# A change to a kernel

A Trainium2 kernel in raw Bass. Each change is traced through the code before it is run; then its result is given, and at the end why.

## The inputs

From the reference program:

~~~python
kernel_name = 'mk_gnn_preln_d2_gnn_r8_1a0f18'
~~~

The reference program's inputs, by name, type and shape:

~~~text
x: float32 [12500, 128]
src: int32 [212500]
dst: int32 [212500]
edge_type_2: int32 [212500]
L0_gnn_W_data: float32 [128, 128]
L0_gnn_b_data: float32 [128]
L0_gnn_W_control: float32 [128, 128]
L0_gnn_b_control: float32 [128]
L0_gnn_W_self: float32 [128, 128]
L0_gnn_b_self: float32 [128]
~~~

## The kernel

This version passes the check below. Parts that the changes do not touch are left out, as marked.

~~~python
from contextlib import ExitStack
import concourse.bass as bass
from concourse import mybir
P = 128
CHUNKS = 8
GROUP = CHUNKS * P
RING = 4
EARLY = 4
WINDOW = 80
NODE_BLOCKS = 4
# ... lines 11 to 22 stand in the diff
QUAD = 4
# ... lines 24 to 28 left out
PARTS = 2
STEP_BLOCKS = 14
# ... lines 31 to 37 stand in the diff
LEAD_TILES = 3
# ... lines 39 to 42 left out
XIN = 3
# ... lines 44 to 47 left out
HOPS = 2
# ... lines 49 to 60 left out
        self.engine, self.semaphore, self.done = engine, semaphore, 0
# ... lines 62 to 65 left out
def gnn_kernel(nc, x, src, dst, edge_type, w_data, b_data, w_control, b_control, w_self, b_self, out):
# ... lines 67 to 69 left out
    real_blocks = -(-n_nodes // P)
    whole = n_nodes // P
    tail = n_nodes - whole * P
    total = -(-real_blocks // NODE_BLOCKS)
    padded = total * BATCH
    pairs = real_blocks // PAIR
# ... lines 76 to 124 left out
        rest = steps_per_hop - lead_steps[k]
# ... lines 126 to 136 left out
        for slot, s in sorted(wanted):
# ... lines 138 to 142 left out
    events = [spread_out(cuts[0])] + [spread_out(hop_wanted(k)) for k in range(1, HOPS + 1)]
# ... lines 144 to 147 left out
    turn_of = {place: r for r, place in enumerate(turns)}
# ... lines 149 to 164 left out
    def quads_of_slot(i):
# ... lines 166 to 173 stand in the diff
    edge_pairs = nc.dram_tensor("edge_pairs", (pair_chunks * P, 2), F32, kind="Internal").ap()
    base_dram = nc.dram_tensor("base_dram", (1, groups), I32, kind="Internal").ap()
    ends_dram = nc.dram_tensor("ends_dram", (2, chunks), F32, kind="Internal").ap()
    with ExitStack() as ctx:
        def sbuf(name, shape, dtype=F32):
            return ctx.enter_context(nc.sbuf_tensor(name, [P, *shape], dtype))
        def semaphore(name):
            return ctx.enter_context(nc.semaphore(name))
        def semaphores(name, n):
# ... lines 183 to 190 stand in the diff
        reload_words = RELOAD_BLOCKS * P
        with nc.sbuf_tensor("big", [P, table_words], F32) as big, nc.sbuf_tensor("stage", [P, STAGE_WORDS], F32) as stage:
            pass
        table_parts = sbuf("table_parts", [real_blocks, PARTS, P], F32R)
# ... lines 195 to 197 left out
        def region(size, dtype=F32, start=None):
            first = cursor[0] if start is None else start
            cursor[0] = first + size
            if first < table_words:
                assert first + size <= table_words
                view = big[:, first:first + size]
            else:
                assert first + size <= table_words + STAGE_WORDS
                view = stage[:, first - table_words:first + size - table_words]
            return view if dtype == F32 else view.bitcast(dtype)
# ... lines 208 to 214 left out
        raw_src, raw_type, raw_dst = (region(chunks, I32) for _ in range(3))
        src_f, type_f, dst_f = (region(chunks) for _ in range(3))
# ... lines 217 to 233 left out
        cell_rows = [region(2 * P).rearrange("p (e n) -> p e n", n=2) for _ in range(2)]
        degrees = [region(KEPT) for _ in range(2)]
# ... lines 236 to 253 stand in the diff
        batch_skew = sbuf("batch_skew", [NODE_BLOCKS])
        batch_squares = sbuf("batch_squares", [NODE_BLOCKS])
# ... lines 256 to 262 stand in the diff
        numbers_before = sbuf("numbers_before", [1])
# ... lines 264 to 270 left out
        checks = sbuf("checks", [8])
# ... lines 272 to 283 stand in the diff
        turned = bank("turned_bank", 1)[:, 0, :]
        count_up = bank("count_up", 1)[:, 0, :]
# ... lines 286 to 290 left out
        x_in = semaphores("x_in", LOADS)
        src_in = semaphore("src_in")
        type_in = semaphore("type_in")
        dst_in = semaphore("dst_in")
# ... lines 295 to 309 left out
        pool_step = semaphore("pool_step")
        h_ready = semaphore("h_ready")
# ... lines 312 to 317 stand in the diff
        message_stored = semaphores("message_stored", MESSAGES)
        sources_ready = semaphore("sources_ready")
        dst_ready = semaphore("dst_ready")
# ... lines 321 to 356 left out
        own_rows_in = semaphores("own_rows_in", 2)
# ... lines 358 to 360 left out
        fresh_made = semaphore("fresh_made")
# ... lines 362 to 365 left out
        fresh_ready = semaphore("fresh_ready")
        scaled_ready = semaphore("scaled_ready")
# ... lines 368 to 374 stand in the diff
        rest_landed = semaphores("rest_landed", HOPS + 1)
# ... lines 376 to 382 left out
        stores = HOPS * total
        def in_blocks(ap, n=NODE_BLOCKS):
            return ap.rearrange("p (b f) -> p b f", b=n)
        def over_features(ap, n):
            return ap[:, 0:n].unsqueeze(2).to_broadcast([P, n, P])
        def held(s):
            return min(NODE_BLOCKS, real_blocks - s * NODE_BLOCKS)
        def counting(n, columns):
            return count_up[:, 0:columns].unsqueeze(1).to_broadcast([P, n, columns])
        def of_batch(table, s):
# ... lines 393 to 400 stand in the diff
                    return k * total + n, s
            return None
# ... lines 403 to 407 left out
        def slots_of(k):
            return groups if k == 0 else hop_groups
        def step_number(k, step):
            return (k - 1) * steps_per_hop + step
        def steps_at(k, i):
            if i >= slots_of(k) and k < HOPS:
                first = (i - slots_of(k)) * LEAD_AT_ONCE
                return [step_number(k + 1, j) for j in range(first, min(first + LEAD_AT_ONCE, lead_steps[k + 1]))]
            if 0 < k and i < hop_groups:
                return [step_number(k, j) for j in range(step_end(k, i - 1), step_end(k, i))]
            return []
# ... lines 419 to 442 left out
        LAST = 6
# ... lines 444 to 489 left out
        def _(sp):
# ... lines 491 to 508 left out
            sp.wait_ge(padded_x, 1)
# ... lines 510 to 519 stand in the diff
                    edges(raw_src, src, src_in)
# ... lines 521 to 537 left out
            def load_nodes(n, k, s, before, own):
# ... lines 539 to 544 left out
                if k == 0:
# ... lines 546 to 553 left out
                    if n >= 2:
                        sp.wait_ge(fresh_made, n - 1)
                    blocks = held(s)
                    sp.dma_start(in_blocks(own_in[:, n % 2, 0:blocks * P], blocks), by_block[:, first:first + blocks, :]
                                 ).then_inc(own_rows_in[n % 2], 16)
# ... lines 559 to 570 stand in the diff
                sp.dma_start(out[first * P:end * P, :].rearrange("(b p) f -> p b f", p=P),
                             in_blocks(scaled[:, n % 2, 0:(end - first) * P], end - first)).then_inc(out_stored[n % 2], 16)
                if s == total - 1:
                    sp.dma_start(out[whole * P:n_nodes, :], scaled[0:tail, n % 2, (whole - first) * P:(whole - first + 1) * P]
                                 ).then_inc(out_stored[n % 2], 16)
            def out_all():
                for parity in range(2):
                    of_out = [n for n in range(stores, events_all) if n % 2 == parity]
                    extra = (events_all - 1) % 2 == parity
                    sp.wait_ge(out_stored[parity], 16 * (len(of_out) + extra))
# ... lines 581 to 583 left out
            with sp.If(flag > 0):
                sp.wait_ge(own_ready, pairs)
                sp.dma_start(by_block, in_blocks(x_all, real_blocks)).then_inc(own_stored, 16)
                sp.wait_ge(own_stored, 16)
# ... lines 588 to 594 stand in the diff
                def store_strip(tile):
                    sp.wait_ge(strip_kept, CELLS * (tile + 1))
                    sp.dma_start(strips[tile], count_strips[tile % 2]).then_inc(strips_stored[tile % 2], 16)
                def load_counts(number):
                    _, _, tile, piece = step_at(number)
                    place = number % COUNT_RING
                    if number >= COUNT_RING:
                        sp.wait_ge(strip_cast, number - COUNT_RING + 1)
                    sp.dma_start(counts_ring[place], strips[tile][:, piece * STEP_BLOCKS:(piece + 1) * STEP_BLOCKS, :]
                                 ).then_inc(counts_in[place], 16)
# ... lines 605 to 617 stand in the diff
                        if number + COUNT_RING < HOPS * steps_per_hop:
                            load_counts(number + COUNT_RING)
                def load_event(k, n, s):
                    load_nodes(n, k, s, event_of[k - 1][s] if k else None, False)
                for k in range(HOPS + 1):
                    for i in range(slots_of(k) + LAST):
                        if k == 0:
# ... lines 625 to 627 left out
                            if i == groups:
                                for parity in range(2):
# ... lines 630 to 649 stand in the diff
                sp.nop()
        @block.gpsimd
        def _(pool):
            pool.memset(one[:, :], 1.0).then_inc(filled, 1)
            pool.memset(one_short[:, :], 1.0).then_inc(filled, 1)
# ... lines 655 to 659 left out
            pool.memset(all_twos[:, :], 2.0).then_inc(lines_made, 1)
            pool.memset(numbers_before[:, :], 0.0).then_inc(lines_made, 1)
            pool.memset(before_cell[:, :, :], 2.0).then_inc(lines_made, 1)
# ... lines 663 to 665 left out
            pool.memset(xin[:, :, :], 0.0).then_inc(filled, 1)
            pool.memset(sums[:, :, :], 0.0).then_inc(filled, 1)
            for row, values in ((lowest_row, lowest), (highest_row, highest)):
                first = 0
                for g in range(1, groups + 1):
                    if g == groups or values[g] != values[first]:
                        last = pool.memset(row[0:1, first:g], float(values[first]))
# ... lines 673 to 690 stand in the diff
                    chunk = group * CHUNKS + c
                    pool.indirect_dma_start(
                        out=rows[:, o % RING, c, :], out_offset=None, in_=tables[k],
                        in_offset=bass.IndirectOffsetOnAxis(ap=index[:, chunk:chunk + 1], axis=0)).then_inc(rows_landed[o % RING], 16)
            for i in range(MESSAGES):
                pool.wait_ge(message_stored[i], 16 * count_of(pairs, MESSAGES, i))
# ... lines 697 to 701 left out
            with pool.If(flag > 0):
                for o in range(EARLY):
                    pool.wait_ge(rows_landed[o], landed_by[o])
# ... lines 705 to 712 stand in the diff
                        pool.wait_ge(prepared, 1)
# ... lines 714 to 719 left out
            with pool.Else():
# ... lines 721 to 729 left out
                for o in range(EARLY, n_places):
                    k, group = places[o]
                    for s in range(DENSE_BATCHES):
                        if fetch_slot[s] == o:
# ... lines 734 to 741 stand in the diff
        @block.scalar
        def _(act):
# ... lines 744 to 747 left out
            def root(n):
                blocks = blocks_of_load(n)
                act.wait_ge(variance_ready, n + 1)
                act.activation(spread[:, blocks], spread[:, blocks], ACT.Sqrt).then_inc(spread_ready, 1)
            def normalise(into, values, scales, biases, n):
                for b in range(n):
                    last = act.activation(into[:, b * P:(b + 1) * P], values[:, b * P:(b + 1) * P], ACT.Relu,
                                          bias=biases[:, b:b + 1], scale=scales[:, b:b + 1])
                return last
            def make_h(i):
                if i >= 2:
                    act.wait_ge(h_turned, i - 1)
                normalise(normed[i % 2], x_all[:, i * PAIR_NODES:(i + 1) * PAIR_NODES], rstd[:, i * PAIR:(i + 1) * PAIR],
                          shift[:, i * PAIR:(i + 1) * PAIR], PAIR).then_inc(h_ready, 1)
            def copy_h(i):
                if i >= 2:
# ... lines 764 to 769 stand in the diff
            for i in range(pairs):
                if i + 1 < pairs:
                    if load_of_pair(i + 1) > load_of_pair(i):
# ... lines 773 to 790 stand in the diff
                for k in range(HOPS + 1):
                    if k:
                        act.wait_ge(index_halved, 1)
# ... lines 794 to 801 stand in the diff
                    tile, w = divmod(nth, CELLS)
# ... lines 803 to 808 left out
                def cast_counts(number):
                    place = number % COUNT_RING
                    act.wait_ge(counts_in[place], 16 * (number // COUNT_RING + 1))
# ... lines 812 to 814 left out
                def part_high(r, piece):
                    first = piece * RELOAD_BLOCKS
                    act.wait_ge(reload_in[r % RELOAD_RING], 16 * (r // RELOAD_RING + 1))
                    act.copy(table_parts[:, first:first + RELOAD_BLOCKS, 0, :], in_blocks(reloaded[r % RELOAD_RING], RELOAD_BLOCKS)
                             ).then_inc(reload_high, 1)
                for k in range(HOPS + 1):
                    for i in range(slots_of(k) + LAST):
# ... lines 822 to 825 left out
                        if k == 1:
# ... lines 827 to 834 stand in the diff
        @block.tensor
        def _(pe):
# ... lines 837 to 881 left out
                last = pe.transpose(edge_bank[0:1, n * P:(n + 1) * P], worst[:, n:n + 1], identity[:, :])
# ... lines 883 to 895 stand in the diff
# ... lines 896 to 903 left out
            def turn_sums(r, s, columns, read):
                if r:
                    pe.wait_ge(fresh_made, read)
# ... lines 907 to 1016 left out
        def _(dve):
# ... lines 1018 to 1045 left out
            def vary_load(n):
                blocks = blocks_of_load(n)
                dve.wait_ge(x_measured, n + 1)
                variances(bn[:, blocks, :], means[:, blocks], skew[:, blocks], squares[:, blocks], spread[:, blocks], variance_ready, done)
            def scale_load(n):
                blocks = blocks_of_load(n)
                dve.wait_ge(spread_ready, n + 1)
                done(dve.reciprocal(rstd[:, blocks], spread[:, blocks]))
                dve.scalar_tensor_tensor(out=shift[:, blocks], in0=means[:, blocks], scalar=-0.5, in1=rstd[:, blocks],
# ... lines 1055 to 1067 stand in the diff
                done(dve.tensor_reduce(group_min[0:tiles, :], by_chunk.rearrange("k (g c) -> k g c", c=CHUNKS), AX_X, ALU.min))
# ... lines 1069 to 1075 left out
            dve.wait_ge(weights_turned, 1)
# ... lines 1077 to 1082 stand in the diff
                    measure_blocks(b, b + 1)
                if load_measured(i):
                    vary_load(load_measured(i))
                if i == EDGE_STEP:
                    dve.wait_ge(dst_ready, 1)
# ... lines 1088 to 1092 left out
                if n is not None:
                    columns = slice(tiles_of_round(n)[0] * P, (tiles_of_round(n)[-1] + 1) * P)
# ... lines 1095 to 1100 stand in the diff
            by_group = local[:, :].rearrange("p (g c) -> p g c", c=CHUNKS)
# ... lines 1102 to 1134 left out
            done(dve.tensor_tensor(pair_tile[:, :, 0], scratch[0], scratch[1], ALU.add))
# ... lines 1136 to 1141 stand in the diff
            finish_done = finish_chain.then_wait
            def take_degrees(s, placed):
                blocks = held(s)
# ... lines 1145 to 1148 left out
                degree = small[:, 0:blocks]
# ... lines 1150 to 1172 stand in the diff
                else:
                    dve.wait_ge(tile_read, turn)
                if k == 0:
# ... lines 1176 to 1185 stand in the diff
                    variances(statistics, batch_means[:, 0:blocks], batch_skew[:, 0:blocks], batch_squares[:, 0:blocks],
# ... lines 1187 to 1189 left out
                    dve.scalar_tensor_tensor(out=batch_shift[:, 0:blocks], in0=batch_means[:, 0:blocks], scalar=-0.5,
                                             in1=batch_rstd[:, 0, 0:blocks], op0=ALU.mult, op1=ALU.mult).then_inc(batch_norm, 1)
                    finish_done(dve.tensor_tensor(factors, batch_rstd[:, 1, 0:blocks], linked[:, 0:blocks], ALU.mult))
# ... lines 1193 to 1213 stand in the diff
                                  table_parts[:, first:first + blocks, 0, :].bitcast(F32), ALU.subtract).then_inc(ready, 1)
            flag = dve.value_load(uneven[0:1, 0:1], min_val=0, max_val=1)
            with dve.If(flag > 0):
# ... lines 1217 to 1221 left out
                for k in range(HOPS + 1):
# ... lines 1223 to 1248 left out
                    if k == 0:
                        dve.tensor_single_scalar(index[:, :], index[:, :], 1, ALU.logical_shift_right).then_inc(index_halved, 1)
# ... lines 1251 to 1257 stand in the diff
                dve.memset(degrees[0][0:1, :], 0.0)
                done(dve.memset(degrees[1][0:1, :], 0.0))
                def make_hot(o):
                    slot, group = o % RING, places[o][1]
                    if o >= RING:
                        dve.wait_ge(summed, o - RING + 1)
                    dve.tensor_tensor(hot[:, slot, :, :], counting(CHUNKS, WINDOW),
                                      local[:, group * CHUNKS:(group + 1) * CHUNKS].unsqueeze(2).to_broadcast([P, CHUNKS, WINDOW]),
                                      ALU.is_equal).then_inc(hot_ready, 1)
# ... lines 1267 to 1328 left out
                def read_tile(k, tile):
                    nth = (k - 1) * DENSE_TILES + tile
                    q, b = divmod(tile, NODE_BLOCKS)
                    if b == 0:
# ... lines 1333 to 1342 stand in the diff
                    for i in range(slots_of(k) + LAST):
# ... lines 1344 to 1366 left out
                        leaving = event_at(k, i - 3)
                        if leaving:
# ... lines 1369 to 1371 left out
                            if is_dense(k, s):
# ... lines 1373 to 1379 stand in the diff
                            take_cells(batch_of_slot(cells_turn_slot, i - 1))
# ... lines 1381 to 1397 left out
~~~

## The check

Each version is built for the chip and then run in the instruction-level simulator with its race detector on. The run must end, and the outputs must be finite and agree with the reference within bounds. A version can fail by a data race, a semaphore race, a deadlock, NaN or inf, wrong values, a read of memory that it has not written, or a refusal by the build. The simulator fills memory that was never written with NaN and refuses most reads of bytes that still belong to an earlier tile.

## Change 1, to the kernel above

~~~diff
--- before.py
+++ after.py
@@ -11,12 +11,15 @@
 BATCH = NODE_BLOCKS * P
 PAIR = 2
 PAIR_NODES = PAIR * P
-MESSAGES = 6
+MESSAGES = 5
+RESTS = 4
+EXACT = 3
 KINDS = 3
 LOADS = 5
 EDGE_STEP = 30
 MEASURED = 3
 EDGE_LOADS = (3, 6, 9)
+SOURCE_STEPS = (6, 9, 12, 15, 19, 23)
 TILES_AT_ONCE = 4
 CELL = 4
 CELLS = P // CELL
@@ -31,7 +34,7 @@
 COUNT_RING = 7
 STRIP_RING = 3
 RELOAD_BLOCKS = 7
-RELOAD_RING = 3
+RELOAD_RING = 2
 RELOADS_AT_ONCE = 3
 STAGE_WORDS = 11264
 DENSE_SLOTS = 80
@@ -166,8 +169,10 @@
         return range(quads_before(i), quads_before(i + 1))
     def slot_of_quad(quad):
         return next(i for i in range(groups) if quads_before(i + 1) > quad)
-    typed_table = nc.dram_tensor("typed_table", (2 * real_blocks * P, P), F32, kind="Internal").ap()
-    tables = [typed_table] + [nc.dram_tensor(f"hop_table{n}", (padded, P), F32, kind="Internal").ap() for n in range(HOPS)]
+    row_parts = EXACT * P
+    typed_table = nc.dram_tensor("typed_table", (2 * real_blocks * P, row_parts), BF16, kind="Internal").ap()
+    tables = [typed_table] + [nc.dram_tensor(f"hop_table{n}", (padded, row_parts), BF16, kind="Internal").ap() for n in range(HOPS)]
+    hop_values = nc.dram_tensor("hop_values", (padded, P), F32, kind="Internal").ap()
     own_rows = nc.dram_tensor("own_rows", (real_blocks * P, P), F32, kind="Internal").ap()
     resid = nc.dram_tensor("resid", (padded, P), F32, kind="Internal").ap()
     strips = nc.dram_tensor("strips", (DENSE_TILES, P, real_blocks, P), U8, kind="Internal").ap()
@@ -183,8 +188,8 @@
             return [semaphore(f"{name}{i}") for i in range(n)]
         index = sbuf("index", [chunks], I32)
         local = sbuf("local", [chunks], I16)
-        rows = sbuf("rows", [RING, CHUNKS, P])
-        hot = sbuf("hot", [RING, CHUNKS, WINDOW])
+        rows = sbuf("rows", [RING, CHUNKS, row_parts], BF16)
+        hot = sbuf("hot", [RING, CHUNKS, WINDOW], BF16)
         sums = sbuf("sums", [2, KEPT])
         table_words = real_blocks * PARTS * P
         piece_words = STEP_BLOCKS * P
@@ -236,18 +241,21 @@
         counts_ring = [region(piece_words // 4, U8, start=table_words + STRIP_RING * piece_words + n * piece_words // 4)
                        .rearrange("p (b n) -> p b n", b=STEP_BLOCKS) for n in range(COUNT_RING)]
         reloaded = [region(reload_words) for _ in range(RELOAD_RING)]
+        split_words = NODE_BLOCKS * row_parts // 2
+        late_split = region(split_words, BF16).rearrange("p (b f) -> p b f", b=NODE_BLOCKS)
         all_sums = region(real_blocks * P, start=0)
         all_degrees = region(real_blocks * P)
-        fresh = sbuf("fresh", [BATCH])
         scaled = sbuf("scaled", [2, BATCH])
         xin = sbuf("xin", [XIN, BATCH])
         own_in = sbuf("own_in", [2, BATCH])
         chunk_ends = own_in[:, 0, 0:2 * P].rearrange("p (a c) -> p a c", a=2)
+        early_split = (own_in[:, :, :].rearrange("p n f -> p (n f)")[:, 0:split_words].bitcast(BF16)
+                       .rearrange("p (b f) -> p b f", b=NODE_BLOCKS))
         one = sbuf("one", [1])
         one_short = sbuf("one_short", [2], BF16)
         identity = sbuf("identity", [P])
-        before_cell = sbuf("before_cell", [NODE_BLOCKS, P])
-        all_twos = sbuf("all_twos", [P])
+        before_cell = sbuf("before_cell", [NODE_BLOCKS, P], BF16)
+        all_twos = sbuf("all_twos", [P], BF16)
         cell_line = sbuf("cell_line", [P])
         batch_bn = sbuf("batch_bn", [NODE_BLOCKS, 6])
         batch_means = sbuf("batch_means", [NODE_BLOCKS])
@@ -256,7 +264,7 @@
         batch_spread = sbuf("batch_spread", [2, NODE_BLOCKS])
         batch_rstd = sbuf("batch_rstd", [2, NODE_BLOCKS])
         batch_shift = sbuf("batch_shift", [NODE_BLOCKS])
-        batch_degree = sbuf("batch_degree", [NODE_BLOCKS])
+        batch_degree = sbuf("batch_degree", [NODE_BLOCKS], BF16)
         linked = sbuf("linked", [NODE_BLOCKS])
         inv = sbuf("inv", [total * NODE_BLOCKS])
         inv_third = sbuf("inv_third", [total * NODE_BLOCKS])
@@ -272,12 +280,20 @@
         uneven = sbuf("uneven", [1], I32)
         ring_index = sbuf("ring_index", [CHUNKS], I32)
         window = sbuf("window", [CHUNKS])
-        flat = rows[:, :].rearrange("p s c f -> p (s c f)")
+        flat = rows[:, :].rearrange("p s c f -> p (s c f)").bitcast(F32)
+        hot_flat = hot[:, :].rearrange("p s c f -> p (s c f)")
         normed = [flat[:, n * PAIR_NODES:(n + 1) * PAIR_NODES] for n in range(2)]
         normed_t = [flat[:, (2 + n) * PAIR_NODES:(3 + n) * PAIR_NODES] for n in range(2)]
-        messages = [flat[:, 4 * PAIR_NODES + n * PAIR * 2 * P:4 * PAIR_NODES + (n + 1) * PAIR * 2 * P]
-                    .rearrange("p (b f) -> p b f", b=PAIR) for n in range(MESSAGES)]
-        wide_hot = hot[:, :].rearrange("p s c f -> p (s c f)")[:, 0:GROUP].rearrange("p (c f) -> p c f", c=CHUNKS)
+        message_words = PAIR * 2 * row_parts // 2
+        messages = [flat[:, 4 * PAIR_NODES + n * message_words:4 * PAIR_NODES + (n + 1) * message_words].bitcast(BF16)
+                    .rearrange("p (b t n f) -> p b t n f", b=PAIR, t=2, n=EXACT) for n in range(MESSAGES)]
+        rest_words = PAIR * 2 * P
+        rests_at = 4 * PAIR_NODES + MESSAGES * message_words
+        rests = [flat[:, rests_at + n * rest_words:rests_at + (n + 1) * rest_words] for n in range(2)]
+        rests += [hot_flat.bitcast(F32)[:, n * rest_words:(n + 1) * rest_words] for n in range(2)]
+        rests = [rest.rearrange("p (b t f) -> p b t f", b=PAIR, t=2) for rest in rests]
+        assert rests_at + 2 * rest_words <= RING * CHUNKS * row_parts // 2 and len(rests) == RESTS
+        wide_hot = hot_flat[:, 0:GROUP].rearrange("p (c f) -> p c f", c=CHUNKS)
         def bank(name, n):
             return ctx.enter_context(nc.psum_tensor(name, [P, n, 512], F32))
         sums_bank = bank("sums_bank", 2)
@@ -312,6 +328,10 @@
         h_turned = semaphore("h_turned")
         h_copied = semaphore("h_copied")
         typed_summed = semaphore("typed_summed")
+        message_made = semaphore("message_made")
+        message_high = semaphore("message_high")
+        message_rest = semaphore("message_rest")
+        message_middle = semaphore("message_middle")
         message_ready = semaphore("message_ready")
         own_ready = semaphore("own_ready")
         own_stored = semaphore("own_stored")
@@ -368,7 +388,12 @@
         high_ready = semaphore("high_ready")
         low_ready = semaphore("low_ready")
         resid_ready = semaphore("resid_ready")
-        table_stored = semaphores("table_stored", 2)
+        split_high = semaphore("split_high")
+        split_rest = semaphore("split_rest")
+        split_middle = semaphore("split_middle")
+        split_ready = semaphore("split_ready")
+        table_stored = semaphore("table_stored")
+        values_stored = semaphores("values_stored", 2)
         resid_stored = semaphores("resid_stored", XIN)
         out_stored = semaphores("out_stored", 2)
         rest_index = semaphore("rest_index")
@@ -393,8 +418,10 @@
             return table[s * BATCH:(s + 1) * BATCH, :].rearrange("(b p) f -> p b f", p=P)
         def count_of(n, ring, place):
             return (n - place + ring - 1) // ring if n > place else 0
-        def table_need(k):
-            return [16 * count_of(k * total, 2, parity) for parity in range(2)]
+        def values_need(n):
+            return 16 * (count_of(n + 1, 2, n % 2) - count_of(total, 2, n % 2))
+        def split_of(k, general):
+            return early_split if k == 0 and not general else late_split
         def event_at(k, slot):
             for n, (at, s) in enumerate(events[k]):
                 if at == slot:
@@ -510,10 +537,11 @@
             for n in range(LOADS):
                 nodes(n)
             both_types = typed_table.rearrange("(b p k) f -> p b (k f)", p=P, k=2)
+            whole_messages = [message.rearrange("p b t n f -> p b (t n f)") for message in messages]
             by_block = own_rows.rearrange("(b p) f -> p b f", p=P)
             for i in range(pairs):
                 sp.wait_ge(message_ready, i + 1)
-                sp.dma_start(both_types[:, i * PAIR:(i + 1) * PAIR, :], messages[i % MESSAGES]
+                sp.dma_start(both_types[:, i * PAIR:(i + 1) * PAIR, :], whole_messages[i % MESSAGES]
                              ).then_inc(message_stored[i % MESSAGES], 16)
                 if i == EDGE_LOADS[0]:
                     sp.wait_ge(padded_edges, 3)
@@ -559,12 +587,15 @@
                 else:
                     sp.wait_ge(resid_stored[before % XIN], 16 * count_of(before + 1, XIN, before % XIN))
                     sp.dma_start(in_blocks(xin[:, place, :]), of_batch(resid, s)).then_inc(xin_in[place], 16)
-            def store_nodes(n, k, s):
+            def store_nodes(n, k, s, general):
                 if k < HOPS:
-                    sp.wait_ge(scaled_ready, n + 1)
-                    sp.dma_start(of_batch(tables[k + 1], s), in_blocks(scaled[:, n % 2, :])).then_inc(table_stored[n % 2], 16)
                     sp.wait_ge(resid_ready, n + 1)
                     sp.dma_start(of_batch(resid, s), in_blocks(xin[:, n % XIN, :])).then_inc(resid_stored[n % XIN], 16)
+                    if k == 1 and not general:
+                        sp.wait_ge(scaled_ready, n + 1)
+                        sp.dma_start(of_batch(hop_values, s), in_blocks(scaled[:, n % 2, :])).then_inc(values_stored[n % 2], 16)
+                    sp.wait_ge(split_ready, n + 1)
+                    sp.dma_start(of_batch(tables[k + 1], s), split_of(k, general)).then_inc(table_stored, 16)
                     return
                 first, end = s * NODE_BLOCKS, min((s + 1) * NODE_BLOCKS, whole)
                 sp.wait_ge(scaled_ready, n + 1)
@@ -588,7 +619,7 @@
                 for k in range(HOPS + 1):
                     for s in range(total):
                         load_nodes(k * total + s, k, s, (k - 1) * total + s, True)
-                        store_nodes(k * total + s, k, s)
+                        store_nodes(k * total + s, k, s, True)
                 out_all()
                 sp.nop()
             with sp.Else():
@@ -605,13 +636,13 @@
                 def reload(r, piece):
                     for s in reload_batches(piece):
                         n = event_of[1][s]
-                        sp.wait_ge(table_stored[n % 2], 16 * count_of(n + 1, 2, n % 2))
+                        sp.wait_ge(values_stored[n % 2], values_need(n))
                     sp.wait_ge(strip_used, last_step_with(piece) + 1)
                     if r >= RELOAD_RING:
                         sp.wait_ge(reload_low, r - RELOAD_RING + 1)
                     first = piece * RELOAD_BLOCKS
                     sp.dma_start(in_blocks(reloaded[r % RELOAD_RING], RELOAD_BLOCKS),
-                                 tables[2][first * P:(first + RELOAD_BLOCKS) * P, :].rearrange("(b p) f -> p b f", p=P)
+                                 hop_values[first * P:(first + RELOAD_BLOCKS) * P, :].rearrange("(b p) f -> p b f", p=P)
                                  ).then_inc(reload_in[r % RELOAD_RING], 16)
                 def load_counts_behind(numbers):
                     for number in numbers:
@@ -630,20 +661,21 @@
                                     sp.wait_ge(strips_stored[parity], 16 * (DENSE_TILES // 2))
                                 for number in range(COUNT_RING):
                                     load_counts(number)
+                        leaving = event_at(k, i - 4)
+                        if leaving:
+                            store_nodes(leaving[0], k, leaving[1], False)
                         if i < slots_of(k):
                             load_counts_behind(steps_at(k, i))
                         if k == 1:
                             for r, piece in reloads_of_slot(i):
                                 reload(r, piece)
-                        coming, leaving = event_at(k, i + 2), event_at(k, i - 4)
+                        coming = event_at(k, i + 2)
                         if i == 0:
                             for slot in range(2):
                                 if event_at(k, slot):
                                     load_event(k, *event_at(k, slot))
-                        if leaving:
-                            store_nodes(leaving[0], k, leaving[1])
-                            if leaving == event_at(k, events[k][-1][0]):
-                                load_counts_behind(number for at in range(slots_of(k), slots_of(k) + LAST) for number in steps_at(k, at))
+                        if leaving and leaving == event_at(k, events[k][-1][0]):
+                            load_counts_behind(number for at in range(slots_of(k), slots_of(k) + LAST) for number in steps_at(k, at))
                         if coming:
                             load_event(k, *coming)
                 out_all()
@@ -673,18 +705,31 @@
                         first = g
                 last.then_inc(limits_made, 1)
             arrivals = 16 * (1 + (full_rows > 0) + (odd_edges > 0))
-            pool.wait_ge(src_in, arrivals)
-            pool.tensor_copy(src_f, raw_src).then_inc(pool_step, 1)
-            pool.wait_ge(type_in, arrivals)
-            pool.tensor_copy(type_f, raw_type).then_inc(pool_step, 1)
-            pool.wait_ge(dst_in, arrivals)
-            pool.tensor_copy(dst_f, raw_dst).then_inc(dst_ready, 1)
-            pool.wait_ge(pool_step, 2)
-            pool.tensor_scalar(type_f, type_f, 0.0, None, ALU.is_equal).then_inc(pool_step, 1)
-            pool.wait_ge(pool_step, 3)
-            pool.tensor_tensor(type_f, type_f, src_f, ALU.add).then_inc(pool_step, 1)
-            pool.wait_ge(pool_step, 4)
-            pool.tensor_tensor(type_f, type_f, src_f, ALU.add).then_inc(sources_ready, 1)
+            def source_step(n):
+                if n == 0:
+                    pool.wait_ge(src_in, arrivals)
+                    pool.tensor_copy(src_f, raw_src).then_inc(pool_step, 1)
+                elif n == 1:
+                    pool.wait_ge(type_in, arrivals)
+                    pool.tensor_copy(type_f, raw_type).then_inc(pool_step, 1)
+                elif n == 2:
+                    pool.wait_ge(dst_in, arrivals)
+                    pool.tensor_copy(dst_f, raw_dst).then_inc(dst_ready, 1)
+                elif n == 3:
+                    pool.wait_ge(pool_step, 2)
+                    pool.tensor_scalar(type_f, type_f, 0.0, None, ALU.is_equal).then_inc(pool_step, 1)
+                elif n == 4:
+                    pool.wait_ge(pool_step, 3)
+                    pool.tensor_tensor(type_f, type_f, src_f, ALU.add).then_inc(pool_step, 1)
+                elif n == 5:
+                    pool.wait_ge(pool_step, 4)
+                    pool.tensor_tensor(type_f, type_f, src_f, ALU.add).then_inc(sources_ready, 1)
+            for i in range(pairs):
+                pool.wait_ge(message_middle, i + 1)
+                message = messages[i % MESSAGES]
+                pool.tensor_tensor(message[:, :, :, 2, :], rests[i % RESTS], message[:, :, :, 1, :], ALU.subtract).then_inc(message_ready, 1)
+                if i in SOURCE_STEPS:
+                    source_step(SOURCE_STEPS.index(i))
             def gather(o):
                 k, group = places[o]
                 for c in range(size_of(group)):
@@ -705,8 +750,7 @@
                 for k in range(HOPS + 1):
                     if k:
                         pool.wait_ge(index_halved, 1)
-                        for parity in range(2):
-                            pool.wait_ge(table_stored[parity], table_need(k)[parity])
+                        pool.wait_ge(table_stored, 16 * k * total)
                     with pool.Fori(0, groups) as g:
                         uses = g + (k * groups + 1)
                         pool.compute_val(uses)
@@ -734,8 +778,7 @@
                             gather_cells(s)
                     if k and o == first_of[k]:
                         pool.wait_ge(index_halved, len(halvings))
-                        for parity in range(2):
-                            pool.wait_ge(table_stored[parity], table_need(k)[parity])
+                        pool.wait_ge(table_stored, 16 * k * total)
                     pool.wait_ge(summed, o - RING + 1)
                     gather(o)
                 pool.nop()
@@ -764,6 +807,14 @@
                     act.wait_ge(typed_summed, i - 1)
                 act.wait_ge(h_turned, i + 1)
                 act.copy(normed_t[i % 2], pair_turned[i % 2]).then_inc(h_copied, 1)
+            def take_high(i):
+                act.wait_ge(message_made, i + 1)
+                if i >= MESSAGES:
+                    act.wait_ge(message_stored[i % MESSAGES], 16 * (i // MESSAGES))
+                act.copy(messages[i % MESSAGES][:, :, :, 0, :], rests[i % RESTS]).then_inc(message_high, 1)
+            def take_middle(i):
+                act.wait_ge(message_rest, i + 1)
+                act.copy(messages[i % MESSAGES][:, :, :, 1, :], rests[i % RESTS]).then_inc(message_middle, 1)
             root(0)
             act.wait_ge(norm_ready, 1)
             make_h(0)
@@ -773,18 +824,32 @@
                         act.wait_ge(norm_ready, load_of_pair(i + 1) + 1)
                     make_h(i + 1)
                 copy_h(i)
+                if i >= 1:
+                    take_high(i - 1)
+                if i >= 2:
+                    take_middle(i - 2)
                 if load_measured(i - 2):
                     root(load_measured(i - 2))
-            def finish(n, k, s, splits):
+            take_high(pairs - 1)
+            take_middle(pairs - 2)
+            take_middle(pairs - 1)
+            def finish(n, k, s, general):
+                first, blocks = s * NODE_BLOCKS, held(s)
+                values = scaled[:, n % 2, :]
                 if k == 0:
                     act.wait_ge(batch_variance, n + 1)
                     act.activation(batch_spread[:, :, :], batch_spread[:, :, :], ACT.Sqrt).then_inc(batch_root, 1)
                     act.wait_ge(batch_norm, n + 1)
-                    normalise(fresh, xin[:, n % XIN, :], batch_rstd[:, 0, :], batch_shift, held(s)).then_inc(fresh_ready, 1)
-                if splits:
-                    first, blocks = s * NODE_BLOCKS, held(s)
-                    act.wait_ge(scaled_ready, n + 1)
-                    act.copy(table_parts[:, first:first + blocks, 0, :], in_blocks(scaled[:, n % 2, 0:blocks * P], blocks)).then_inc(high_ready, 1)
+                    normalise(values, xin[:, n % XIN, :], batch_rstd[:, 0, :], batch_shift, blocks).then_inc(fresh_ready, 1)
+                split = split_of(k, general)
+                act.wait_ge(scaled_ready, n + 1)
+                if n:
+                    act.wait_ge(table_stored, 16 * n)
+                act.copy(split[:, :, 0:P], in_blocks(values)).then_inc(split_high, 1)
+                if k == 0 and not general:
+                    act.copy(table_parts[:, first:first + blocks, 0, :], in_blocks(values[:, 0:blocks * P], blocks)).then_inc(high_ready, 1)
+                act.wait_ge(split_rest, n + 1)
+                act.copy(split[:, :, P:2 * P], in_blocks(scaled[:, (n + 1) % 2, :])).then_inc(split_middle, 1)
             act.wait_ge(prepared, 1)
             flag = act.value_load(uneven[0:1, 0:1], min_val=0, max_val=1)
             with act.If(flag > 0):
@@ -794,8 +859,8 @@
                     with act.Fori(0, groups) as g:
                         act.wait_ge(rest_done, g + (k * groups + 1))
                         act.copy(ring_index[:, :], index[:, ds(g * CHUNKS, CHUNKS)]).then_inc(rest_index, 1)
-                    for s in range(total):
-                        finish(k * total + s, k, s, False)
+                    for s in range(total if k < HOPS else 0):
+                        finish(k * total + s, k, s, True)
                 act.nop()
             with act.Else():
                 def keep_cell(nth):
@@ -827,8 +892,8 @@
                             for r, piece in reloads_of_slot(i - 1):
                                 part_high(r, piece)
                         finishing = event_at(k, i - 3)
-                        if finishing and k == 0:
-                            finish(finishing[0], k, finishing[1], True)
+                        if finishing and k < HOPS:
+                            finish(finishing[0], k, finishing[1], False)
                         for number in steps_at(k, i):
                             cast_counts(number)
                 act.nop()
@@ -883,13 +948,13 @@
             last.then_inc(worst_turned, 1)
             def sum_rows(bank, slot, size, hots, columns):
                 for c in range(size):
-                    last = pe.matmul(sums_bank[:, bank, 0:columns], rows[:, slot, c, :], hots[:, c, :],
-                                     start=(c == 0), stop=(c == size - 1))
+                    for n in range(EXACT):
+                        last = pe.matmul(sums_bank[:, bank, 0:columns], rows[:, slot, c, n * P:(n + 1) * P], hots[:, c, :],
+                                         start=(c == 0 and n == 0), stop=(c == size - 1 and n == EXACT - 1))
                 return last
             def count_edges(bank, size, hots, columns):
                 for c in range(size):
-                    upper = hots[:, c, :].bitcast(BF16).rearrange("p (w t) -> p w t", t=2)[:, :, 1]
-                    last = pe.matmul(sums_bank[0:1, bank, P:P + columns], one_short[:, 0:1], upper,
+                    last = pe.matmul(sums_bank[0:1, bank, P:P + columns], one_short[:, 0:1], hots[:, c, :],
                                      start=(c == 0), stop=(c == size - 1))
                 return last
             def wait_small(reads):
@@ -1055,13 +1120,18 @@
                                          op0=ALU.mult, op1=ALU.mult).then_inc(norm_ready, 1)
             biases = b_all[:, :].unsqueeze(1).to_broadcast([P, PAIR, KINDS * P])
             def add_biases(i):
-                if i >= MESSAGES:
-                    dve.wait_ge(message_stored[i % MESSAGES], 16 * (i // MESSAGES))
+                if i >= RESTS:
+                    dve.wait_ge(message_ready, i - RESTS + 1)
                 dve.wait_ge(typed_summed, i + 1)
                 made = wide[:, i % 2 * PAIR:(i % 2 + 1) * PAIR, 0:KINDS * P]
-                dve.tensor_tensor(messages[i % MESSAGES], made[:, :, 0:2 * P], biases[:, :, 0:2 * P], ALU.add).then_inc(message_ready, 1)
+                dve.tensor_tensor(rests[i % RESTS].rearrange("p b t f -> p b (t f)"), made[:, :, 0:2 * P], biases[:, :, 0:2 * P], ALU.add
+                                  ).then_inc(message_made, 1)
                 dve.tensor_tensor(in_blocks(x_all[:, i * PAIR_NODES:(i + 1) * PAIR_NODES], PAIR), made[:, :, 2 * P:3 * P],
                                   biases[:, :, 2 * P:3 * P], ALU.add).then_inc(own_ready, 1)
+            def leave_rest(i):
+                dve.wait_ge(message_high, i + 1)
+                dve.tensor_tensor(rests[i % RESTS], rests[i % RESTS], messages[i % MESSAGES][:, :, :, 0, :], ALU.subtract
+                                  ).then_inc(message_rest, 1)
             def find_bases():
                 dve.wait_ge(min_turned, 1)
                 by_chunk = edge_bank[0:tiles, 0:P]
@@ -1077,6 +1147,8 @@
             dve.tensor_copy(w_all[:, :], turned[:, 0:KINDS * P]).then_inc(weights_copied, 1)
             for i in range(pairs):
                 add_biases(i)
+                if i:
+                    leave_rest(i - 1)
                 if load_measured(i - 2):
                     scale_load(load_measured(i - 2))
                 for b in blocks_measured(i):
@@ -1095,6 +1167,7 @@
                     dve.wait_ge(edges_turned, n + 1)
                     dve.tensor_copy((index if n < rounds else local)[:, columns], edge_bank[:, 0:columns.stop - columns.start]
                                     ).then_inc(edges_copied, 1)
+            leave_rest(pairs - 1)
             dve.wait_ge(edges_copied, 2 * rounds)
             dve.tensor_copy(scratch[0], local[:, 0:pair_chunks]).then_inc(step, 1)
             dve.wait_ge(base_in, 64)
@@ -1136,6 +1209,7 @@
             dve.tensor_scalar(scratch[0], own_src, 5, node_bits, ALU.logical_shift_right, ALU.bitwise_and)
             done(dve.tensor_scalar(scratch[1], own_dst, CELL - 1, None, ALU.bitwise_and))
             dve.tensor_tensor(pair_tile[:, :, 1], scratch[0], scratch[1], ALU.add).then_inc(pairs_made, 1)
+            dve.memset(scaled[:, :, :], 0.0)
             dve.wait_ge(filled, 5)
             dve.wait_ge(prepared, 1)
             finish_chain = Steps(dve, batch_step)
@@ -1150,23 +1224,22 @@
                 dve.tensor_copy(batch_degree[:, 0:blocks], degree)
                 dve.tensor_scalar(linked_now, degree, 0.0, None, ALU.is_gt)
                 dve.tensor_scalar(spread_now[:, 1, :], degree, 1.0, None, ALU.max).then_inc(degree_read, 1)
-            def finish(n, k, s, source, turn, splits, own=None):
+            def finish(n, k, s, source, turn, general, own=None):
                 blocks = held(s)
                 columns = blocks * P
                 nodes_in = xin[:, n % XIN, 0:columns]
                 factors = inv[:, s * NODE_BLOCKS:s * NODE_BLOCKS + blocks]
                 thirds = inv_third[:, s * NODE_BLOCKS:s * NODE_BLOCKS + blocks]
-                into = scaled[:, n % 2, 0:columns]
+                values = scaled[:, n % 2, 0:columns]
                 spread_now = batch_spread[:, :, 0:blocks]
-                def scaled_free():
-                    if n - 2 >= stores:
-                        dve.wait_ge(out_stored[n % 2], 16 * ((n - 2 - stores) // 2 + 1))
-                    elif n >= 2:
-                        dve.wait_ge(table_stored[n % 2], 16 * (n // 2))
                 if 0 < n <= stores:
-                    dve.wait_ge(resid_ready, n)
+                    dve.wait_ge(split_ready, n)
                 elif n > stores:
                     dve.wait_ge(scaled_ready, n)
+                if n - 2 >= stores:
+                    dve.wait_ge(out_stored[n % 2], 16 * ((n - 2 - stores) // 2 + 1))
+                elif n > stores and not general:
+                    dve.wait_ge(values_stored[n % 2], values_need(n - 2))
                 if source is None:
                     source = turned[:, 0:columns]
                     dve.wait_ge(stage_turned, turn + 1)
@@ -1176,10 +1249,10 @@
                     if own is None:
                         dve.wait_ge(own_rows_in[n % 2], 16 * (n // 2 + 1))
                         own = own_in[:, n % 2, 0:columns]
-                    dve.tensor_tensor(fresh[:, 0:columns], source, own, ALU.add).then_inc(fresh_made, 1)
+                    dve.tensor_tensor(values, source, own, ALU.add).then_inc(fresh_made, 1)
                     dve.wait_ge(xin_in[n % XIN], 16 * (count_of(n + 1, XIN, n % XIN) + (s == total - 1)))
                     dve.wait_ge(fresh_made, n + 1)
-                    finish_done(dve.scalar_tensor_tensor(out=nodes_in, in0=fresh[:, 0:columns], scalar=0.0, in1=nodes_in,
+                    finish_done(dve.scalar_tensor_tensor(out=nodes_in, in0=values, scalar=0.0, in1=nodes_in,
                                                          op0=ALU.max, op1=ALU.add))
                     statistics = batch_bn[:, 0:blocks, :]
                     finish_done(measure(statistics, nodes_in, blocks))
@@ -1193,21 +1266,26 @@
                     dve.tensor_scalar(thirds, factors, 1.0 / (HOPS + 1), None, ALU.mult)
                     dve.wait_ge(fresh_ready, n + 1)
                 else:
-                    dve.tensor_tensor(in_blocks(fresh[:, 0:columns], blocks), in_blocks(source, blocks),
+                    dve.tensor_tensor(in_blocks(values, blocks), in_blocks(source, blocks),
                                       over_features(factors if k < HOPS else thirds, blocks), ALU.mult).then_inc(fresh_made, 1)
                     dve.wait_ge(xin_in[n % XIN], 16 * (count_of(n + 1, XIN, n % XIN) + (n % XIN == (total - 1) % XIN)))
                     dve.wait_ge(fresh_made, n + 1)
-                scaled_free()
                 if k == HOPS:
-                    dve.tensor_tensor(into, fresh[:, 0:columns], nodes_in, ALU.add).then_inc(scaled_ready, 1)
+                    dve.tensor_tensor(values, values, nodes_in, ALU.add).then_inc(scaled_ready, 1)
                     return
-                dve.tensor_tensor(in_blocks(into, blocks), in_blocks(fresh[:, 0:columns], blocks), over_features(factors, blocks), ALU.mult
+                dve.scalar_tensor_tensor(out=nodes_in, in0=values, scalar=1.0 / (HOPS + 1), in1=nodes_in,
+                                         op0=ALU.mult, op1=ALU.add).then_inc(resid_ready, 1)
+                dve.tensor_tensor(in_blocks(values, blocks), in_blocks(values, blocks), over_features(factors, blocks), ALU.mult
                                   ).then_inc(scaled_ready, 1)
-                dve.scalar_tensor_tensor(out=nodes_in, in0=fresh[:, 0:columns], scalar=1.0 / (HOPS + 1), in1=nodes_in,
-                                         op0=ALU.mult, op1=ALU.add).then_inc(resid_ready, 1)
-                if splits:
-                    first = s * NODE_BLOCKS
-                    part_low(first, blocks, in_blocks(into, blocks), high_ready, n + 1, low_ready)
+                if k == 1 and n > total and not general:
+                    dve.wait_ge(values_stored[(n + 1) % 2], values_need(n - 1))
+                split, rest = split_of(k, general), in_blocks(scaled[:, (n + 1) % 2, :])
+                dve.wait_ge(split_high, n + 1)
+                dve.tensor_tensor(rest, in_blocks(scaled[:, n % 2, :]), split[:, :, 0:P], ALU.subtract).then_inc(split_rest, 1)
+                if k == 0 and not general:
+                    part_low(s * NODE_BLOCKS, blocks, in_blocks(values, blocks), high_ready, n + 1, low_ready)
+                dve.wait_ge(split_middle, n + 1)
+                dve.tensor_tensor(split[:, :, 2 * P:3 * P], rest, split[:, :, P:2 * P], ALU.subtract).then_inc(split_ready, 1)
             def part_low(first, blocks, values, parted, count, ready):
                 dve.wait_ge(parted, count)
                 dve.tensor_tensor(table_parts[:, first:first + blocks, 1, :], values,
@@ -1251,7 +1329,7 @@
                     for s in range(total):
                         if k == 0:
                             take_degrees(s, 0)
-                        finish(k * total + s, k, s, None, k * total + s, False)
+                        finish(k * total + s, k, s, None, k * total + s, True)
                 dve.nop()
             with dve.Else():
                 finish_chain.done = 0
@@ -1333,10 +1411,13 @@
                         before = max(s for s in range(DENSE_BATCHES) if s % 2 == q % 2)
                         earlier = event_of[k][q - 2] if q >= 2 else (event_of[k - 1][before] if k > 1 else total - 1)
                         dve.wait_ge(fresh_made, earlier + 1)
+                        if k == 1 and q == 0:
+                            dve.wait_ge(table_stored, 16 * total)
                     dve.wait_ge(strip_used, step_number(k, tile_last[k][tile]) + 1)
                     dve.tensor_reduce(own_in[:, q % 2, b * P:(b + 1) * P],
                                       wide[:, nth % 4, 0:PARTS * P].rearrange("p (n f) -> p f n", n=PARTS), AX_X, ALU.add
                                       ).then_inc(tile_read, 1)
+                dve.wait_ge(message_ready, pairs)
                 make_hot(0)
                 make_hot(1)
                 for k in range(HOPS + 1):
@@ -1373,7 +1454,7 @@
                                 finish(n, k, s, own_in[:, s % 2, :], ((k - 1) * DENSE_TILES + (s + 1) * NODE_BLOCKS), False)
                             else:
                                 own = x_all[:, s * BATCH:s * BATCH + held(s) * P] if k == 0 else None
-                                finish(n, k, s, None, turn_of[k, s], k == 0, own)
+                                finish(n, k, s, None, turn_of[k, s], False, own)
                         if k == 0 and i - 1 in place_slot:
                             take_places(batch_of_slot(place_slot, i - 1))
                         if k == 0 and i - 1 in cells_turn_slot:
~~~

### Trace

1. Hunks in order.
- Constants: MESSAGES 5, RESTS 4, EXACT 3, SOURCE_STEPS, RELOAD_RING 2.
- DRAM tables become BF16 rows of 384; `hop_values` (F32) is new.
- `rows` and `hot` become BF16; `late_split` (stage) and `early_split` (over `own_in`) are new; `fresh` goes; `before_cell`, `all_twos`, `batch_degree` become BF16.
- `messages` and `rests` are views over `rows` and `hot`.
- New semaphores: four `message_*`, four `split_*`, one `table_stored`, two `values_stored`.
- SP: message stores, `store_nodes`, reload from `hop_values`, stores moved ahead of count loads and reloads.
- Pool: source steps interleaved with third message parts; one table wait.
- Act: `take_high`, `take_middle`, a longer `finish`, now for k < HOPS.
- PE: three matmuls per chunk, bf16 counts.
- DVE: `rests`, `leave_rest`, memset of `scaled`, reworked `finish`, waits before `read_tile` and `make_hot`.

2. Space. `rows` holds 4·8·384 bf16 = 24576 B against 16384 B; `hot` 5120 B against 10240 B; `fresh` frees 2048 B, `before_cell` 1024 B, `all_twos` 256 B. The sum shrinks slightly. In `rows` (6144 words), `rests_at` = 1024 + 5·768 = 4864, and 4864 + 1024 = 5888 fits. Two rests in `hot` take 1024 of 1280 words. In the stage: strips 3·1792 = 5376, counts 7·448 = 3136, reloads 2·896 = 1792, so `late_split` occupies 10304 to 11072 of 11264. The region assertion holds.

3. Message chain, i = 0. DVE writes `rests[0]` (`message_made` 1); act copies part 0 (`message_high` 1); DVE subtracts in place (`message_rest` 1); act copies part 1 (`message_middle` 1); Pool writes part 2 (`message_ready` 1); SP stores. Each handoff has a semaphore. At i = 4, `rests[0]` is reused after `message_ready` 1, Pool's last read. At i = 5, `messages[0]` is reused after `message_stored[0]` 16. In a middle trip i = 12, act waits `message_stored[2]` 32, the stores of 2 and 7. At the end, `take_high(pairs - 1)` needs only `add_biases(pairs - 1)`, and `leave_rest(pairs - 1)` follows the DVE loop. `(t n f)` and the table's `(k f)` are both 768 elements. Pool's operands are SBUF only.

4. Does this chain lock? Act trip i needs `add_biases(i-1)` and `leave_rest(i-2)`, both by DVE trip i-1. DVE trip i needs `copy_h(i)` and `take_high(i-1)`, both early in act trip i, and `root` follows them before `scale_load`. Pool's steps 0, 1, 2 stand at i = 6, 9, 12, while SP loads the edges at 3, 6, 9 after `message_ready` 4, 7, 10. `dst_ready` comes at 12, before DVE needs it at 30. `pool_step` is 2 before step 3, as waited. No cycle appears.

5. Are `rows` and `hot` reused too early? Pool gathers only after every `message_stored`, hence after every `message_ready`, so the rests in `rows` are dead too. DVE has `wait_ge(message_ready, pairs)` before `make_hot(0)`. On the uneven branch `wide_hot` is written in omitted lines; its order there cannot be read, and that branch runs only for an uneven input.

6. `early_split` lies over `own_in`. `chunk_ends` uses those bytes during preparation, and act writes after `prepared`. At k = 0 the even path passes `x_all` as own and loads no own rows. The first later writer is `read_tile` at k = 1, and q = 0 waits `table_stored` 16·total, with q = 1 behind it on DVE. The uneven path takes `late_split` instead, which leaves its loads into `own_in` alone.

7. `finish`, n = 0. `scaled[0]` holds values and `scaled[1]` the rest. `split_high` 1 precedes the subtraction, `split_middle` 1 the last part. n = 1 waits `split_ready` 1, so act's read of `scaled[1]` is over. Act waits `table_stored` 16·n before overwriting the split, so the single semaphore has one store in flight. At k = 1, n = total + 1, the rest overwrites the values of n = total, and `values_need(total)` = 16 covers that store. At n = stores, the slot was the rest of n - 1, which had already waited for its values store; at n = stores + 1 the wait is `values_need(stores - 1)`. From stores + 2 on `out_stored` holds. The counts close.

8. Unwritten tails: a short last batch leaves columns of `scaled` that act copies in full. `dve.memset(scaled[:, :, :], 0.0)` precedes them, with later DVE increments on the path to act. Stale finite values may reach padded table rows, which hold no real nodes.

9. In-place updates: residual first, then `values` scaled in place on the same engine; the scaling's input was finished through `fresh_ready` or `fresh_made`. The Trainium skill says same-engine read-after-write on VectorE needs a semaphore; the later rest read has it through `split_high`.

10. Does SP lock at k = 1? Act `finish(n)` at slot at+3 waits for the store of n - 1, made by SP at the previous event's slot + 4, so no later than that same slot, now ahead of counts and reloads. SP's earlier count waits need act's casts of the earlier slot, already past. With ring 2, a third reload in slot j needs `reload_low` of the first, which act starts in slot j+1 before its own finish. The DVE line calling `part_low` is omitted, as is the call of `read_tile`; if either stood behind or ahead of its `finish` unfavourably, a cycle would form. The printed act order, `part_high` before finish, shows none.

11. PE: each chunk runs three bf16 products against one bf16 hot, start only at c = 0, n = 0, stop only at the last. Parts of 8 bits each restore about 24 bits, and 0/1 hots are exact. `count_edges` pairs bf16 with bf16. Degrees in bf16 are exact up to 256. The Trainium skill says TensorE accumulates in FP32 in PSUM.

12. Weighing: the riskiest new access is the split over `own_in`, closed by the `table_stored` wait ahead of the first `read_tile`. The remaining doubt is a slot-order cycle among SP, act and DVE with the shorter reload ring, whose deciding lines are omitted. Nothing printed fails, so the forecast is a pass, with deadlock as the main alternative.

Verdict before the run: it passes the check (chance of passing: 69 in 100).

### Result

The version passed the check. It also gave the right result on a Trainium2 chip.

## Why change 1 passed

A near version deadlocked:

~~~text
DeadlockException: Deadlock detected!
simulate(): machine quiescent with 42 timeline(s) still parked — deadlock:
  core 0 I-1272: parked on SemWait { wait: SyncWait { sync_type: semaphore, id: 183, ant_name: Some("strip_cast"), wait_mode: sem_ge_imm, wait_value: Some(130), wait_reg: None }, receive_overhead_ns: 0 }
  core 0 I-18415: parked on SemWait { wait: SyncWait { sync_type: semaphore, id: 212, ant_name: Some("table_stored"), wait_mode: sem_ge_imm, wait_value: Some(480), wait_reg: None }, receive_overhead_ns: 8 }
[cut]
~~~

From that version to this one:

~~~diff
--- before.py
+++ after.py
@@ -662,4 +662,7 @@
                                 for number in range(COUNT_RING):
                                     load_counts(number)
+                        leaving = event_at(k, i - 4)
+                        if leaving:
+                            store_nodes(leaving[0], k, leaving[1], False)
                         if i < slots_of(k):
                             load_counts_behind(steps_at(k, i))
@@ -667,13 +670,11 @@
                             for r, piece in reloads_of_slot(i):
                                 reload(r, piece)
-                        coming, leaving = event_at(k, i + 2), event_at(k, i - 4)
+                        coming = event_at(k, i + 2)
                         if i == 0:
                             for slot in range(2):
                                 if event_at(k, slot):
                                     load_event(k, *event_at(k, slot))
-                        if leaving:
-                            store_nodes(leaving[0], k, leaving[1], False)
-                            if leaving == event_at(k, events[k][-1][0]):
-                                load_counts_behind(number for at in range(slots_of(k), slots_of(k) + LAST) for number in steps_at(k, at))
+                        if leaving and leaving == event_at(k, events[k][-1][0]):
+                            load_counts_behind(number for at in range(slots_of(k), slots_of(k) + LAST) for number in steps_at(k, at))
                         if coming:
                             load_event(k, *coming)
~~~

The weak place is SP's order within a slot. In slot i, `load_counts_behind(steps_at(k, i))` loads count `number + COUNT_RING`, and `load_counts` then waits `strip_cast` for `number + 1`. That needs act's cast of the same step, which act issues at the end of its own slot i, after `finish` for the event at i - 3. That `finish` holds `act.wait_ge(table_stored, 16 * n)`. When events stand in adjacent slots, the store it needs is SP's `event_at(k, i - 4)` of the same slot i.

The near version puts `store_nodes` after the count loads and reloads. Its message shows `strip_cast` parked at 130, the value that `load_counts` waits for before loading count 136 (136 - 7 + 1), and `table_stored` at 480, which is 30 stores. Likely the second is act's `finish(30)`, waiting for the store of event 29 behind SP's parked load. The message does not name the engines, and Pool and DVE also wait on `table_stored`.

Here `store_nodes(leaving[0], k, leaving[1], False)` precedes both. Of the count waits, SP then has only those of earlier slots ahead of the store, and act's casts for those precede its slot i `finish`. The deciding order is the code's: SP's waits stand one after another in its own instruction stream, so the store must stand before the wait that depends on it.

The trace in hindsight. Step 10 decided it: the store is "now ahead of counts and reloads" and "no later than that same slot". One false step: step 3 says that `take_high(pairs - 1)` "needs only `add_biases(pairs - 1)`", but `take_high` also waits `message_stored` once `i >= MESSAGES`; that is the store of an earlier message, so no cycle follows. One loose step: step 10 says "The DVE line calling `part_low` is omitted", but `finish` prints one call, with `high_ready, n + 1, low_ready`; only the reload's call is left out. Recounted and right: `rests` end at word 5888 of 6144, `late_split` ends at 11072 of 11264, and `values_need(total)` is 16. Steps 5 and 10 rested partly on left-out lines. The run settles step 10's doubt about the two-place reload ring for the tested input, in the simulator, and the chip's result was right. The uneven branch of step 5 stays open, as the page does not show that it ran.

To carry over. When a new wait ties an engine's work to a store, check on the storing queue which waits stand ahead of that store in the same slot, and whether any of them needs what the waiting engine does later.
